# A change to a kernel

A Trainium2 kernel in raw Bass. Each change is traced through the code before it is run; then its result is given, and at the end why.

## The inputs

From the reference program:

~~~python
kernel_name = 'mk_vit_tower_d1_tok_img512_r4_b161ea'
~~~

The reference program's inputs, by name, type and shape:

~~~text
x: float32 [16, 3, 112, 112]
L0_tok_W_patch: float32 [768, 128]
L0_tok_b_patch: float32 [128]
L0_tok_pos_embed: float32 [1, 49, 128]
L0_tok_W_coord: float32 [128, 8]
L0_tok_b_coord: float32 [8]
L0_tok_W_spinor: float32 [128, 4]
L0_tok_b_spinor: float32 [4]
L0_tok_W_embed: float32 [8, 128]
L0_tok_b_embed: float32 [128]
L0_tok_ln_gamma: float32 [128]
L0_tok_ln_beta: float32 [128]
L0_tok_W_out: float32 [128, 128]
L0_tok_b_out: float32 [128]
L0_attn_Wq: float32 [128, 128]
L0_attn_bq: float32 [128]
L0_attn_Wk: float32 [128, 128]
L0_attn_bk: float32 [128]
L0_attn_Wv: float32 [128, 128]
L0_attn_bv: float32 [128]
L0_attn_gn_w: float32 [128]
L0_attn_gn_b: float32 [128]
L0_attn_gamma: float32 []
L0_ffn_Wr: float32 [128, 64]
L0_ffn_sWg: float32 [2, 128, 128]
L0_ffn_sWu: float32 [2, 128, 128]
L0_ffn_sWd: float32 [2, 128, 128]
L0_ffn_Wg: float32 [64, 128, 128]
L0_ffn_Wu: float32 [64, 128, 128]
L0_ffn_Wd: float32 [64, 128, 128]
~~~

## The kernel

This version passes the check below. Parts that the changes do not touch are left out, as marked.

~~~python
from contextlib import ExitStack
import numpy as np
import concourse.bass as bass
from concourse import mybir
ALU = mybir.AluOpType
ACT = mybir.ActivationFunctionType
AX = mybir.AxisListType
F32 = mybir.dt.float32
F32R = mybir.dt.float32r
BATCH, CHANNELS, IMG, PATCH = 16, 3, 112, 16
GRID = IMG // PATCH
SEQ = GRID * GRID
TOKENS = BATCH * SEQ
DIM = 128
PDIM = CHANNELS * PATCH * PATCH
KCHUNKS = PDIM // 128
COORD, SPINOR = 8, 4
CS = COORD + SPINOR
HEADS = 8
HD = DIM // HEADS
EXPERTS, SHARED, TOPK = 64, 2, 6
ALL_EXPERTS = EXPERTS + SHARED
EPS = 1e-5
PAIR = 2 * SEQ
PAIRS = TOKENS // PAIR
HALF = TOKENS // 2
QUAD = PAIRS // 2
BITS = 6
SENT = 8
WCOLS = 3 * DIM
STEP = 3
# ... lines 32 to 45 stand in the diff
    keep = same & (diff >= 0)
    cpair = np.zeros((PAIR, PAIR + 2 * BITS * PAIR), np.float32)
    cpair[:, 0:PAIR] = same
    for b in range(BITS):
        bit = (np.maximum(diff, 0) >> b) & 1
        mask = keep if b == 0 else np.ones_like(keep)
        cpair[:, PAIR * (1 + b):PAIR * (2 + b)] = bit * mask
        cpair[:, PAIR * (1 + BITS + b):PAIR * (2 + BITS + b)] = (1 - bit) * mask
    return c128, cpair
def build(nc, patches, w_patch, pos, cols, bias_cs, rows, small_w, embed_w, gamma, c128_d, cpair_d,
          experts_w, out):
    with ExitStack() as ctx:
        def sb(name, shape, dt=F32):
            return ctx.enter_context(nc.sbuf_tensor(name, shape, dt))
        def sem(name):
# ... lines 61 to 67 stand in the diff
        rowv = sb("rowv", [PAIR, 4, DIM])
        smallw = sb("smallw", [128, CS + 4 * DIM + EXPERTS])
# ... lines 70 to 89 stand in the diff
        tB = sb("tB", [128, TOKENS])
# ... lines 91 to 111 stand in the diff
        prob = sb("prob", [PAIR, PAIRS, EXPERTS + SENT])
        gate = sb("gate", [PAIR, PAIRS, EXPERTS])
        repl = v_tok[:, :, :].rearrange("p c n -> p (c n)")[:, 0:PAIRS * (EXPERTS + SENT)].rearrange(
            "p (c n) -> p c n", c=PAIRS)
        top8 = sb("top8", [PAIR, PAIRS, 8])
        r_stat = sb("r_stat", [PAIR, 4, PAIRS])
        x_hi = sb("x_hi", [128, TOKENS], F32R)
        x_lo = sb("x_lo", [128, TOKENS], F32R)
        w_hi = sb("w_hi", [128, STEP, WCOLS], F32R)
        w_lo = sb("w_lo", [128, STEP, WCOLS], F32R)
        gate_bc = sb("gate_bc", [128, STEP, TOKENS])
        weighted = gate_bc[0:PAIR, :, :].rearrange("p a n -> p (a n)")[:, 0:PAIRS * DIM].rearrange("p (c n) -> p c n", c=PAIRS)
        hid_hi = sb("hid_hi", [128, RING, HALF], F32R)
        hid_lo = sb("hid_lo", [128, RING, HALF], F32R)
        ps = ctx.enter_context(nc.psum_tensor("ps", [128, 8, 512], F32))
        def wide(j, b, m=128):
            return ps[0:m, 4 * j + b, 0:HALF]
        def tall(c, b, n=DIM):
            return ps[0:PAIR, 4 * (c // QUAD) + b, (c % QUAD) * n:(c % QUAD + 1) * n]
        def talls(j, b, n=DIM):
            return ps[0:PAIR, 4 * j + b, 0:QUAD * n].rearrange("p (c n) -> p c n", n=n)
        def turned(c, bank, m=128):
            return ps[0:m, bank, (c % QUAD) * PAIR:(c % QUAD + 1) * PAIR]
        def qs(j):
            return slice(j * QUAD, (j + 1) * QUAD)
        def hs(j):
            return slice(j * HALF, (j + 1) * HALF)
# ... lines 139 to 145 stand in the diff
        gates_stored = sem("gates_stored")
        gate_in = [sem(f"gate_in{k}") for k in range(STEP)]
        out_stored = sem("out_stored")
        p_embed = sem("p_embed")
# ... lines 150 to 152 left out
        p_bias = sem("p_bias")
        p_h = sem("p_h")
        p_turn1 = sem("p_turn1")
        p_q = sem("p_q")
        p_k = sem("p_k")
        p_v = sem("p_v")
        p_score = sem("p_score")
        p_attn = sem("p_attn")
        p_gmean = sem("p_gmean")
        p_gvar = sem("p_gvar")
        p_turn2 = sem("p_turn2")
# ... lines 164 to 169 stand in the diff
        a_sq = sem("a_sq")
        a_turn1 = sem("a_turn1")
        a_q = sem("a_q")
        a_k = sem("a_k")
        a_gmean = sem("a_gmean")
        a_gsq = sem("a_gsq")
        a_xhi = sem("a_xhi")
        a_y2T = sem("a_y2T")
# ... lines 178 to 185 stand in the diff
        g_half = sem("g_half")
        v_prep = sem("v_prep")
        v_x = sem("v_x")
        v_cs = sem("v_cs")
# ... lines 190 to 200 stand in the diff
        v_gsum = sem("v_gsum")
        v_cen = sem("v_cen")
# ... lines 203 to 208 stand in the diff
        pool_chain = sem("pool_chain")
        gu_hi_ready = sem("gu_hi_ready")
# ... lines 211 to 215 left out
        silu_ready = sem("silu_ready")
        gated_ready = sem("gated_ready")
# ... lines 218 to 224 stand in the diff
        gu_cols, dn_cols = slice(0, 2 * DIM), slice(2 * DIM, WCOLS)
        def raw(e, cols):
# ... lines 227 to 232 left out
                return
            eng.wait_ge(s, value)
# ... lines 235 to 243 stand in the diff
                    sp.dma_start(smallw[:], small_w).then_inc(in_small, 16)
                    sp.dma_start(embw[:], embed_w).then_inc(in_small, 16)
            sp.dma_start(c128[:], c128_d).then_inc(in_const, 16)
            sp.dma_start(rowv[:], rows.broadcast_to([PAIR, 4, DIM])).then_inc(in_const, 16)
            sp.dma_start(gam[:, 0:1], gamma.broadcast_to([PAIR, 1])).then_inc(in_const, 16)
            sp.dma_start(cpair[:], cpair_d).then_inc(in_const, 16)
            n = ALL_EXPERTS // WLOADS
            for g in range(WLOADS):
                sp.dma_start(raw_w[:, g * n:(g + 1) * n, :], experts_w[:, g * n:(g + 1) * n, :]).then_inc(in_experts, 16)
            def load_gate(e, k):
                sp.dma_start(gate_bc[:, k, :], gates_dram[bass.ds(e, 1), :].broadcast_to([128, TOKENS])).then_inc(gate_in[k], 16)
            for j in range(2):
                sp.wait_ge(v_gateT, j + 1)
                sp.dma_start(gates_dram[SHARED:, hs(j)], gateT[:, hs(j)]).then_inc(gates_stored, 16)
            sp.wait_ge(gates_stored, 32)
            sp.wait_ge(v_h2, 2)
            for e in range(SHARED, STEP):
                load_gate(e, e)
            with sp.Fori(1, ROUNDS) as t:
                for k in range(STEP):
                    sp.wait_ge(gated_ready, UNITS * t - UNITS + 2 * k + 2)
                    load_gate(STEP * t + k, k)
            for j in range(2):
                sp.wait_ge(fin_ready, j + 1)
                sp.dma_start(out[:, hs(j)], tC[:, hs(j)]).then_inc(out_stored, 16)
            sp.wait_ge(out_stored, 32)
        @block.gpsimd
        def _(pool):
            steps = [0]
            def link(ins):
                steps[0] += 1
                ins.then_inc(pool_chain, 1)
                pool.wait_ge(pool_chain, steps[0])
# ... lines 277 to 310 stand in the diff
            def rounds(t, first):
                for u in range(UNITS):
# ... lines 313 to 320 left out
                    nc.gpsimd.tensor_tensor(gated[:, k, :], silu[:, k, :], gate_bc[:, u // 2, hs(u % 2)],
                                            ALU.mult).then_inc(gated_ready, 1)
# ... lines 323 to 325 left out
        @block.scalar
        def _(act):
# ... lines 328 to 366 stand in the diff
                nc.scalar.activation(g_mean[:, j * gh:(j + 1) * gh], ps[0:PAIR, 4 * j, 0:gh], ACT.Copy,
                                     scale=1.0 / (SEQ * HD)).then_inc(a_gmean, 1)
# ... lines 369 to 378 stand in the diff
                copy(x_hi[:, hs(j)], wide(j, 3), a_xhi)
            def router_exp(j):
                act.wait_ge(v_logit, j + 1)
                nc.scalar.activation(prob[:, qs(j), 0:EXPERTS], gate[:, qs(j), :], ACT.Exp).then_inc(a_exp, 1)
            def residual(j):
                act.wait_ge(p_resT, j + 1)
# ... lines 385 to 395 stand in the diff
            def gate_up_hi(e, k):
                at_least(act, up_ready, 2 * e - 2 * STEP + 2)
                nc.scalar.activation(w_hi[:, k, gu_cols], raw(e, gu_cols), ACT.Copy).then_inc(gu_hi_ready, 1)
            def down_hi(e, k):
                at_least(act, down_done, 2 * e - 2 * STEP + 2)
                nc.scalar.activation(w_hi[:, k, dn_cols], raw(e, dn_cols), ACT.Copy).then_inc(dn_hi_ready, 1)
            gate_up_hi(0, 0)
# ... lines 403 to 408 stand in the diff
                at_least(act, down_done, n - RING + 1)
                nc.scalar.activation(hid_hi[:, k, :], ps[:, 2 * k + 1, 0:HALF], ACT.Copy).then_inc(hid_hi_ready, 1)
            def rounds(t, first, final):
                for u in range(UNITS):
# ... lines 413 to 415 left out
                    nc.scalar.activation(silu[:, u % RING, :], ps[:, 2 * (u % RING), 0:HALF], ACT.Silu).then_inc(silu_ready, 1)
# ... lines 417 to 428 left out
        def _(dve):
            steps = [0]
            def link(ins):
                steps[0] += 1
                ins.then_inc(dve_chain, 1)
                dve.wait_ge(dve_chain, steps[0])
# ... lines 435 to 465 stand in the diff
                link(last)
# ... lines 467 to 497 stand in the diff
                                        ALU.add).then_inc(v_v, 1)
# ... lines 499 to 509 stand in the diff
            def by_head(ap):
                return ap.rearrange("p c (h d) -> p (c h) d", d=HD)
            def over_head(t, j):
                return t[:, j * gh:(j + 1) * gh].unsqueeze(2).broadcast_to([PAIR, gh, HD])
            def group_sum(j):
                dve.wait_ge(p_attn, QUAD * (j + 1))
                nc.vector.tensor_reduce(g_sum[:, j * gh:(j + 1) * gh], by_head(talls(j, 1)), AX.X,
                                        ALU.add).then_inc(v_gsum, 1)
            def group_center(j):
# ... lines 519 to 527 stand in the diff
                                        AX.X, ALU.add).then_inc(v_gsum, 1)
            def group_var(j):
                dve.wait_ge(p_gvar, j + 1)
# ... lines 531 to 543 stand in the diff
                nc.vector.tensor_tensor(h_tok[:, qs(j), :], h_tok[:, qs(j), :], weighted[:, qs(j), :],
# ... lines 545 to 553 stand in the diff
                                        ALU.subtract).then_inc(v_xlo, 1)
            over_experts = [PAIR, QUAD, EXPERTS]
            def over(i, j):
                return r_stat[:, i, qs(j)].unsqueeze(2).broadcast_to(over_experts)
            def router_max(j):
                dve.wait_ge(p_logit, j + 1)
                link(nc.vector.tensor_reduce(r_stat[:, 0, qs(j)], talls(j, 2, EXPERTS), AX.X, ALU.max))
                nc.vector.tensor_tensor(gate[:, qs(j), :], talls(j, 2, EXPERTS), over(0, j), ALU.subtract).then_inc(v_logit, 1)
            def router_top(j):
                probs = prob[:, qs(j), 0:EXPERTS]
                dve.wait_ge(a_exp, j + 1)
                link(nc.vector.tensor_reduce(r_stat[:, 1, qs(j)], probs, AX.X, ALU.add))
                link(nc.vector.reciprocal(r_stat[:, 2, qs(j)], r_stat[:, 1, qs(j)]))
                dve.wait_ge(g_prep, 1)
                link(nc.vector.tensor_tensor(probs, probs, over(2, j), ALU.mult))
                for c in range(j * QUAD, (j + 1) * QUAD):
                    last = nc.vector.max(top8[:, c, :], prob[:, c, :])
                link(last)
                link(nc.vector.memset(top8[:, qs(j), TOPK:], -1.0))
                for c in range(j * QUAD, (j + 1) * QUAD):
                    last = nc.vector.match_replace(repl[:, c, :], top8[:, c, :], prob[:, c, :], -2.0)
                link(last)
                link(nc.vector.tensor_reduce(r_stat[:, 0, qs(j)], top8[:, qs(j), 0:TOPK], AX.X, ALU.add))
                link(nc.vector.reciprocal(r_stat[:, 3, qs(j)], r_stat[:, 0, qs(j)]))
                link(nc.vector.scalar_tensor_tensor(out=gate[:, qs(j), :], in0=repl[:, qs(j), 0:EXPERTS], scalar=-1.5,
                                                    in1=probs, op0=ALU.is_lt, op1=ALU.mult))
                nc.vector.tensor_tensor(gate[:, qs(j), :], gate[:, qs(j), :], over(3, j), ALU.mult).then_inc(v_gate, 1)
# ... lines 581 to 591 stand in the diff
            group_center(0)
            decayed(QUAD + 2)
            group_squares(0)
# ... lines 595 to 611 stand in the diff
                at_least(dve, up_ready, 2 * e - 2 * STEP + 2)
                nc.vector.tensor_tensor(w_lo[:, k, gu_cols], raw(e, gu_cols), w_hi[:, k, gu_cols].bitcast(F32),
# ... lines 614 to 621 left out
            router_max(1)
            router_top(1)
# ... lines 624 to 629 left out
            def rounds(t, first, final):
                for u in range(UNITS):
# ... lines 632 to 635 left out
                    nc.vector.tensor_tensor(up, up, gated[:, k, :], ALU.mult).then_inc(hid_ready, 1)
# ... lines 637 to 648 left out
            for j in range(2):
                dve.wait_ge(down_done, UNITS * ROUNDS - 1 + j)
                nc.vector.tensor_tensor(tC[:, hs(j)], ps[:, 6 + j, 0:HALF], tA[:, hs(j)], ALU.add).then_inc(fin_ready, 1)
# ... lines 652 to 689 stand in the diff
                pe.wait_ge(a_turn1, j + 1)
                mm(wide(j, 0), w_q, tA[:, hs(j)], start=True, stop=True).then_inc(p_q, 1)
                mm(wide(j, 1), w_k, tA[:, hs(j)], start=True, stop=True).then_inc(p_k, 1)
                for c in range(j * QUAD, (j + 1) * QUAD):
# ... lines 694 to 700 stand in the diff
                    pe.wait_ge(a_k, j + 1)
                for g in range(2):
# ... lines 703 to 714 stand in the diff
                gh = HEADS * QUAD
                pe.wait_ge(v_gsum, n)
                mm(ps[0:PAIR, 4 * j + b, 0:gh], same_image, g_sum[:, j * gh:(j + 1) * gh], start=True, stop=True).then_inc(s, 1)
            def turn_normalised(j):
                pe.wait_ge(v_norm2, j + 1)
                turn(j, 4 * j + 3, n_tok, p_turn2)
            def logits(j):
                pe.wait_ge(a_y2T, j + 1)
                for c in range(j * QUAD, (j + 1) * QUAD):
                    ins = mm(tall(c, 2, EXPERTS), tB[:, pr(c)], w_router, start=True, stop=True)
                ins.then_inc(p_logit, 1)
            def residual(j):
                pe.wait_ge(g_sumres, j + 1)
                turn(j, 4 * j + 1, h_tok, p_resT)
# ... lines 729 to 738 stand in the diff
            scores(QUAD + 2)
            attend(QUAD + 1)
            group_total(2, 0, 2, p_gvar)
            scores(QUAD + 3)
            attend(QUAD + 2)
            attend(QUAD + 3)
# ... lines 745 to 757 left out
            def down(t, u, first, last):
# ... lines 759 to 765 left out
                split_product(ps[:, 6 + u % 2, 0:HALF], w_hi[:, e, 2 * DIM:], w_lo[:, e, 2 * DIM:], hid_hi[:, k, :],
                              hid_lo[:, k, :], first, last).then_inc(down_done, 1)
            def unit(t, u, between):
# ... lines 769 to 773 left out
                split_product(ps[:, 2 * k, 0:HALF], w_hi[:, e, 0:DIM], w_lo[:, e, 0:DIM], x_hi[:, hs(u % 2)],
                              x_lo[:, hs(u % 2)], True, True).then_inc(gate_ready, 1)
# ... lines 776 to 778 left out
                split_product(ps[:, 2 * k + 1, 0:HALF], w_hi[:, e, DIM:2 * DIM], w_lo[:, e, DIM:2 * DIM],
                              x_hi[:, hs(u % 2)], x_lo[:, hs(u % 2)], True, True).then_inc(up_ready, 1)
# ... lines 781 to 793 left out
                down(ROUNDS - 1, u, False, True)
# ... lines 795 to 801 stand in the diff
    a = {k.replace("L0_", ""): np.asarray(v) for k, v in inputs.items()}
    c128, cpair = layout_constants()
    x = a["x"].reshape(BATCH, CHANNELS, GRID, PATCH, GRID, PATCH).transpose(1, 3, 5, 0, 2, 4)
    embed = np.zeros((CS, 2 * DIM), np.float32)
    embed[0:COORD, 0:DIM] = a["tok_W_embed"]
    embed[COORD:, DIM:] = 1.0
# ... lines 808 to 814 stand in the diff
                          a["attn_bk"]], axis=1),
        "bias_cs": np.concatenate([a["tok_b_coord"], a["tok_b_spinor"]])[:, None],
        "rows": np.stack([a["tok_b_out"], a["attn_bv"], a["attn_gn_w"], a["attn_gn_b"]])[None],
        "small_w": np.concatenate([a["tok_W_coord"], a["tok_W_spinor"], a["tok_W_out"], a["attn_Wq"].T, a["attn_Wk"].T,
                                   a["attn_Wv"].T, a["ffn_Wr"]], axis=1),
        "embed_w": embed,
        "gamma": a["attn_gamma"].reshape(1, 1),
        "c128": c128,
        "cpair": cpair,
        "experts_w": np.concatenate(gates_up, axis=2).transpose(1, 0, 2),
# ... lines 825 to 835 left out
~~~

## The check

Each version is built for the chip and then run in the instruction-level simulator with its race detector on. The run must end, and the outputs must be finite and agree with the reference within bounds. A version can fail by a data race, a semaphore race, a deadlock, NaN or inf, wrong values, a read of memory that it has not written, or a refusal by the build. The simulator fills memory that was never written with NaN and refuses most reads of bytes that still belong to an earlier tile.

## Change 1, to the kernel above

~~~diff
--- before.py
+++ after.py
@@ -32,14 +32,15 @@
 ROUNDS = ALL_EXPERTS // STEP
 UNITS = 2 * STEP
 RING = 3
+ATTN_BUFS = 3
 LAG = 3
 WLOADS = 6
 def layout_constants():
-    c128 = np.zeros((128, 128 + 128 + HEADS + 1), np.float32)
+    c128 = np.zeros((128, 128 + 128 + 2 + 1), np.float32)
     c128[:, 0:128] = np.eye(128)
     c128[:, 128:256] = np.eye(128) - 1.0 / 128
-    c128[:, 256:256 + HEADS] = np.arange(128)[:, None] // HD == np.arange(HEADS)[None, :]
-    c128[:, 256 + HEADS] = 1.0 / 128
+    c128[:, 256:258] = np.arange(128)[:, None] // HD % 2 == np.arange(2)[None, :]
+    c128[:, 258] = 1.0 / 128
     tok = np.arange(PAIR)
     same = tok[:, None] // SEQ == tok[None, :] // SEQ
     diff = tok[None, :] - tok[:, None]
@@ -61,7 +62,7 @@
             return ctx.enter_context(nc.semaphore(name))
         gates_dram = nc.dram_tensor("gates_dram", [ALL_EXPERTS, TOKENS], F32, kind="Internal").ap()
         raw_w = sb("raw_w", [128, ALL_EXPERTS, WCOLS])
-        c128 = sb("c128", [128, 256 + HEADS + 1])
+        c128 = sb("c128", [128, 256 + 2 + 1])
         cpair = sb("cpair", [PAIR, PAIR * (1 + 2 * BITS)])
         colv = sb("colv", [128, 6])
         csb = sb("csb", [CS, 1])
@@ -70,20 +71,22 @@
         embw = sb("embw", [CS, 2 * DIM])
         posT = sb("posT", [128, SEQ])
         gam = sb("gam", [PAIR, BITS])
+        warm = sb("warm", [1, 1])
         ident = c128[:, 0:128]
         center = c128[:, 128:256]
-        head_mask = c128[:, 256:256 + HEADS]
-        mean_col = c128[:, 256 + HEADS:257 + HEADS]
+        parity_mask = c128[:, 256:258]
+        mean_col = c128[:, 258:259]
         same_image = cpair[:, 0:PAIR]
         b_patch, b_embed, ln_gamma, ln_beta, bq, bk = (colv[:, i:i + 1] for i in range(6))
         b_out, bv, gn_w, gn_b = (rowv[:, i, :] for i in range(4))
         w_cs = smallw[:, 0:CS]
         w_out, w_q, w_k, w_v = (smallw[:, CS + i * DIM:CS + (i + 1) * DIM] for i in range(4))
         w_router = smallw[:, CS + 4 * DIM:]
-        big = sb("big", [128, 8 * TOKENS])
-        pat = big[:, 0:KCHUNKS * TOKENS].rearrange("p (k t) -> p k t", k=KCHUNKS)
-        wpat = big[:, KCHUNKS * TOKENS:KCHUNKS * TOKENS + PDIM].rearrange("p (k n) -> p k n", k=KCHUNKS)
-        q_blk = big[:, :].rearrange("p (h t) -> p h t", h=HEADS)
+        big = sb("big", [128, KCHUNKS * TOKENS + PDIM])
+        pat = big[:, 0:KCHUNKS * TOKENS].rearrange("p (j k t) -> p j k t", j=2, k=KCHUNKS)
+        wpat = big[:, KCHUNKS * TOKENS:].rearrange("p (k n) -> p k n", k=KCHUNKS)
+        q_par = big[:, 0:2 * TOKENS].rearrange("p (h t) -> p h t", h=2)
+        attn = big[0:PAIR, 2 * TOKENS:(2 + ATTN_BUFS) * TOKENS].rearrange("p (r t) -> p r t", r=ATTN_BUFS)
         silu, gated = (big[:, i * RING * HALF:(i + 1) * RING * HALF].rearrange("p (r n) -> p r n", r=RING)
                        for i in range(2))
         tA = sb("tA", [128, TOKENS])
@@ -91,21 +94,21 @@
         tC = sb("tC", [128, TOKENS])
         w_og = sb("w_og", [128, DIM])
         beta_bc = sb("beta_bc", [128, PAIR])
-        bq_mask = sb("bq_mask", [128, HEADS])
+        bq_mask = sb("bq_mask", [128, 2])
         h_tok = sb("h_tok", [PAIR, PAIRS, DIM])
         n_tok = sb("n_tok", [PAIR, PAIRS, DIM])
         v_tok = sb("v_tok", [PAIR, PAIRS, DIM])
         out_bias = sb("out_bias", [PAIR, DIM])
         decay = sb("decay", [PAIR, PAIR])
         dfac = sb("dfac", [PAIR, PAIR])
-        attn = sb("attn", [PAIR, 2, HEADS * PAIR])
-        cs_val, cs_sq = attn[0:CS, 0, :], attn[0:CS, 1, :]
-        gateT = attn[0:EXPERTS, 0, :]
+        narrow = sb("narrow", [EXPERTS, 2, TOKENS])
+        cs_val, cs_sq = narrow[0:CS, 0, :], narrow[0:CS, 1, :]
+        gateT = narrow[:, 0, :]
         stat = sb("stat", [PAIR, PAIRS, 6])
         mv = sb("mv", [PAIR, PAIRS, 2])
         var_eps = sb("var_eps", [PAIR, 3, PAIRS])
         rstd = sb("rstd", [PAIR, 3, PAIRS])
-        half_neg = sb("half_neg", [PAIR, PAIRS])
+        half_neg = sb("half_neg", [PAIR, HEADS * QUAD])
         g_sum = sb("g_sum", [PAIR, HEADS * PAIRS])
         g_mean = sb("g_mean", [PAIR, HEADS * PAIRS])
         g_rstd = sb("g_rstd", [PAIR, HEADS * PAIRS])
@@ -139,7 +142,7 @@
         def pr(c):
             return slice(c * PAIR, (c + 1) * PAIR)
         in_w = sem("in_w")
-        in_patch = [sem(f"in_patch{k}") for k in range(KCHUNKS)]
+        in_patch = [[sem(f"in_patch{j}{p}") for p in range(KCHUNKS // 2)] for j in range(2)]
         in_small = sem("in_small")
         in_const = sem("in_const")
         in_experts = sem("in_experts")
@@ -164,6 +167,7 @@
         p_logit = sem("p_logit")
         p_resT = sem("p_resT")
         p_gateT = sem("p_gateT")
+        a_warm = sem("a_warm")
         a_cs = sem("a_cs")
         a_man = sem("a_man")
         a_bq = sem("a_bq")
@@ -178,8 +182,8 @@
         a_exp = sem("a_exp")
         a_resT = sem("a_resT")
         g_prep = sem("g_prep")
-        g_decay = sem("g_decay")
-        g_pow = sem("g_pow")
+        g_pow = [sem(f"g_pow{i}") for i in range(3)]
+        g_groot = sem("g_groot")
         g_res = sem("g_res")
         g_ones = sem("g_ones")
         g_sumres = sem("g_sumres")
@@ -190,11 +194,11 @@
         v_q = sem("v_q")
         v_h = sem("v_h")
         v_norm2 = sem("v_norm2")
-        v_wt = sem("v_wt")
+        g_wt = sem("g_wt")
         v_enh = sem("v_enh")
         v_xc = sem("v_xc")
         v_bias = sem("v_bias")
-        v_var = sem("v_var")
+        v_var = [sem(f"v_var{i}") for i in range(3)]
         v_norm = sem("v_norm")
         v_v = sem("v_v")
         v_mask = sem("v_mask")
@@ -203,6 +207,8 @@
         v_h2 = sem("v_h2")
         v_xlo = sem("v_xlo")
         v_logit = sem("v_logit")
+        g_gam = sem("g_gam")
+        v_decay = sem("v_decay")
         v_gate = sem("v_gate")
         v_gateT = sem("v_gateT")
         dve_chain = sem("dve_chain")
@@ -218,7 +224,6 @@
         hid_ready = sem("hid_ready")
         hid_hi_ready = sem("hid_hi_ready")
         hid_lo_ready = sem("hid_lo_ready")
-        a_gsd = sem("a_gsd")
         v_gvar = sem("v_gvar")
         down_done = sem("down_done")
         fin_ready = sem("fin_ready")
@@ -235,9 +240,10 @@
         @block.sync
         def _(sp):
             sp.dma_start(wpat, w_patch).then_inc(in_w, 16)
-            for k in range(KCHUNKS):
-                sp.dma_start(pat[:, k, :], patches[:, k, :]).then_inc(in_patch[k], 16)
-                if k == 0:
+            for j in range(2):
+                for p in range(KCHUNKS // 2):
+                    sp.dma_start(pat[:, j, 2 * p:2 * p + 2, :], patches[:, j, 2 * p:2 * p + 2, :]).then_inc(in_patch[j][p], 16)
+                if j == 0:
                     sp.dma_start(colv[:], cols).then_inc(in_small, 16)
                     sp.dma_start(posT[:], pos).then_inc(in_small, 16)
                     sp.dma_start(csb[:], bias_cs).then_inc(in_small, 16)
@@ -277,34 +283,46 @@
             nc.gpsimd.memset(half_neg[:], -0.5).then_inc(g_half, 1)
             nc.gpsimd.memset(prob[:, :, EXPERTS:], -1.0).then_inc(g_prep, 1)
             pool.wait_ge(in_const, 64)
-            for b in range(1, BITS):
+            for b in range(1, BITS - 1):
                 link(nc.gpsimd.tensor_tensor(gam[:, b:b + 1], gam[:, b - 1:b], gam[:, b - 1:b], ALU.mult))
-            for b in range(BITS):
-                bit = cpair[:, PAIR * (1 + b):PAIR * (2 + b)]
-                nbit = cpair[:, PAIR * (1 + BITS + b):PAIR * (2 + BITS + b)]
-                dst = decay[:] if b == 0 else dfac[:]
-                link(nc.gpsimd.tensor_scalar(dst, bit, gam[:, b:b + 1], None, ALU.mult))
-                link(nc.gpsimd.tensor_tensor(dst, dst, nbit, ALU.add))
-                if b:
-                    link(nc.gpsimd.tensor_tensor(decay[:], decay[:], dfac[:], ALU.mult))
+            b = BITS - 1
+            nc.gpsimd.tensor_tensor(gam[:, b:b + 1], gam[:, b - 1:b], gam[:, b - 1:b], ALU.mult).then_inc(g_gam, 1)
             pool.wait_ge(g_half, 1)
-            def inverse_root(n, stage, j):
-                pool.wait_ge(v_var, n)
+            def inverse_root(stage, j):
+                pool.wait_ge(v_var[stage], j + 1)
                 nc.gpsimd.tensor_tensor(rstd[:, stage, qs(j)], var_eps[:, stage, qs(j)], half_neg[:, 0:QUAD],
-                                        ALU.pow).then_inc(g_pow, 1)
-            inverse_root(1, 0, 0)
-            inverse_root(2, 0, 1)
-            inverse_root(3, 1, 0)
-            inverse_root(4, 1, 1)
-            for j in range(2):
+                                        ALU.pow).then_inc(g_pow[stage], 1)
+            gh = HEADS * QUAD
+            def shifted_residual(j):
                 pool.wait_ge(v_norm, j + 1)
                 nc.gpsimd.tensor_tensor(h_tok[:, qs(j), :], h_tok[:, qs(j), :],
                                         gn_b.unsqueeze(1).broadcast_to([PAIR, QUAD, DIM]), ALU.add).then_inc(g_res, 1)
-            for j in range(2):
-                inverse_root(5 + j, 2, j)
+            def group_gain(j):
+                pool.wait_ge(v_cen, j + 1)
+                nc.gpsimd.tensor_tensor(weighted[:, qs(j), :], n_tok[:, qs(j), :],
+                                        gn_w.unsqueeze(1).broadcast_to([PAIR, QUAD, DIM]), ALU.mult).then_inc(g_wt, 1)
+            def group_root(j):
+                pool.wait_ge(v_gvar, j + 1)
+                nc.gpsimd.tensor_tensor(g_rstd[:, j * gh:(j + 1) * gh], g_sum[:, j * gh:(j + 1) * gh], half_neg[:],
+                                        ALU.pow).then_inc(g_groot, 1)
+            def residual_sum(j):
                 pool.wait_ge(v_norm2, j + 1)
                 nc.gpsimd.tensor_tensor(h_tok[:, qs(j), :], h_tok[:, qs(j), :], n_tok[:, qs(j), :],
                                         ALU.add).then_inc(g_sumres, 1)
+            inverse_root(0, 0)
+            inverse_root(1, 0)
+            inverse_root(0, 1)
+            inverse_root(1, 1)
+            shifted_residual(0)
+            shifted_residual(1)
+            group_gain(0)
+            group_root(0)
+            inverse_root(2, 0)
+            group_gain(1)
+            residual_sum(0)
+            group_root(1)
+            inverse_root(2, 1)
+            residual_sum(1)
             pool.wait_ge(v_h2, 2)
             nc.gpsimd.memset(gate_bc[:, 0:SHARED, :], 1.0).then_inc(g_ones, 1)
             pool.wait_ge(g_ones, 1)
@@ -328,39 +346,40 @@
             def copy(out_ap, in_ap, s):
                 nc.scalar.activation(out_ap, in_ap, ACT.Copy).then_inc(s, 1)
             act.wait_ge(in_small, 80)
-            for j in range(2):
+            nc.scalar.activation(warm[:], csb[0:1, :], ACT.Exp).then_inc(a_warm, 1)
+            def spinor_square(j):
                 act.wait_ge(p_cs, j + 1)
                 nc.scalar.activation(cs_sq[:, hs(j)], wide(j, 1, CS), ACT.Square, bias=csb[:, 0:1]).then_inc(a_cs, 1)
-            for j in range(2):
+            def manifold(j):
                 act.wait_ge(p_man, 2 * j + 1)
                 nc.scalar.activation(tB[:, hs(j)], wide(j, 2), ACT.Identity, bias=b_embed).then_inc(a_man, 1)
-            for j in range(2):
+            def centred_square(j):
                 act.wait_ge(p_center, j + 1)
                 act.wait_ge(v_enh, j + 1)
                 nc.scalar.activation(tB[:, hs(j)], wide(j, 0), ACT.Square).then_inc(a_sq, 1)
-            act.wait_ge(in_const, 64)
-            nc.scalar.activation(bq_mask[:], head_mask, ACT.Copy, scale=bq).then_inc(a_bq, 1)
-            act.wait_ge(a_bq, 1)
-            def masked_query(j, h):
-                nc.scalar.activation(q_blk[:, h, hs(j)], wide(j, 0), ACT.Identity, bias=bq_mask[:, h:h + 1],
-                                     scale=head_mask[:, h:h + 1]).then_inc(a_q, 1)
+            def masked_query(j):
+                act.wait_ge(p_q, j + 1)
+                nc.scalar.activation(q_par[:, 0, hs(j)], wide(j, 0), ACT.Identity, bias=bq_mask[:, 0:1],
+                                     scale=parity_mask[:, 0:1]).then_inc(a_q, 1)
             def keys(j):
                 act.wait_ge(p_k, j + 1)
                 nc.scalar.activation(tB[:, hs(j)], wide(j, 1), ACT.Identity, bias=bk).then_inc(a_k, 1)
-            act.wait_ge(p_turn1, 1)
-            copy(tA[:, hs(0)], wide(0, 3), a_turn1)
-            act.wait_ge(p_q, 1)
-            masked_query(0, 0)
-            masked_query(0, 1)
-            keys(0)
-            act.wait_ge(p_turn1, 2)
-            copy(tA[:, hs(1)], wide(1, 3), a_turn1)
-            masked_query(0, 2)
-            masked_query(0, 3)
-            act.wait_ge(p_q, 2)
-            for h in range(HEADS // 2):
-                masked_query(1, h)
-            keys(1)
+            def turned_input(j):
+                act.wait_ge(p_turn1, j + 1)
+                copy(tA[:, hs(j)], wide(j, 3), a_turn1)
+            spinor_square(0)
+            manifold(0)
+            centred_square(0)
+            spinor_square(1)
+            manifold(1)
+            centred_square(1)
+            act.wait_ge(in_const, 64)
+            nc.scalar.activation(bq_mask[:], parity_mask, ACT.Copy, scale=bq).then_inc(a_bq, 1)
+            act.wait_ge(a_bq, 1)
+            for j in range(2):
+                turned_input(j)
+                masked_query(j)
+                keys(j)
             gh = HEADS * QUAD
             def group_mean(j):
                 act.wait_ge(p_gmean, j + 1)
@@ -369,10 +388,6 @@
             def group_square(j):
                 act.wait_ge(v_cen, j + 1)
                 nc.scalar.activation(v_tok[:, qs(j), :], n_tok[:, qs(j), :], ACT.Square).then_inc(a_gsq, 1)
-            def group_root(j):
-                act.wait_ge(v_gvar, j + 1)
-                nc.scalar.activation(g_mean[:, j * gh:(j + 1) * gh], g_sum[:, j * gh:(j + 1) * gh],
-                                     ACT.Sqrt).then_inc(a_gsd, 1)
             def normalised(j):
                 act.wait_ge(p_turn2, j + 1)
                 copy(tB[:, hs(j)], wide(j, 3), a_y2T)
@@ -385,11 +400,9 @@
                 copy(tA[:, hs(j)], wide(j, 1), a_resT)
             group_mean(0)
             group_square(0)
-            group_root(0)
             normalised(0)
             group_mean(1)
             group_square(1)
-            group_root(1)
             residual(0)
             router_exp(0)
             act.wait_ge(in_experts, 16 * WLOADS)
@@ -403,6 +416,7 @@
             gate_up_hi(1, 1)
             normalised(1)
             router_exp(1)
+            nc.scalar.activation(warm[:], csb[0:1, :], ACT.Silu).then_inc(a_warm, 1)
             residual(1)
             def hidden_hi(n, k):
                 act.wait_ge(hid_ready, n + 1)
@@ -435,31 +449,39 @@
             dve.wait_ge(in_small, 80)
             nc.vector.tensor_scalar(w_og[:], w_out, ln_gamma, None, ALU.mult).then_inc(v_prep, 1)
             nc.vector.tensor_copy(beta_bc[:], ln_beta.broadcast_to([128, PAIR])).then_inc(v_prep, 1)
-            for j in range(2):
+            def embed(j):
                 dve.wait_ge(p_embed, j + 1)
                 nc.vector.scalar_tensor_tensor(
                     out=tA[:, hs(j)].rearrange("p (b s) -> p b s", s=SEQ),
                     in0=wide(j, 0).rearrange("p (b s) -> p b s", s=SEQ), scalar=b_patch,
                     in1=posT[:].unsqueeze(1).broadcast_to([128, BATCH // 2, SEQ]),
                     op0=ALU.add, op1=ALU.add).then_inc(v_x, 1)
-            for j in range(2):
+            def coordinates(j):
                 dve.wait_ge(a_cs, j + 1)
                 nc.vector.tensor_scalar(cs_val[:, hs(j)], wide(j, 1, CS), csb[:, 0:1], None, ALU.add).then_inc(v_cs, 1)
-            for j in range(2):
+            def enhance(j):
                 dve.wait_ge(a_man, j + 1)
                 dve.wait_ge(p_man, 2 * j + 2)
                 link(nc.vector.tensor_tensor(tC[:, hs(j)], wide(j, 3), tB[:, hs(j)], ALU.mult))
                 nc.vector.tensor_tensor(tC[:, hs(j)], tC[:, hs(j)], tA[:, hs(j)], ALU.add).then_inc(v_enh, 1)
-            for j in range(2):
+            def centred(j):
                 dve.wait_ge(a_sq, j + 1)
                 nc.vector.tensor_copy(tA[:, hs(j)], wide(j, 0)).then_inc(v_xc, 1)
-            dve.wait_ge(in_const, 64)
-            dve.wait_ge(p_bias, 1)
-            nc.vector.tensor_tensor(out_bias[:], ps[0:PAIR, 3, 0:DIM], b_out, ALU.add).then_inc(v_bias, 1)
-            for j in range(2):
+            def output_bias():
+                dve.wait_ge(in_const, 64)
+                dve.wait_ge(p_bias, 1)
+                nc.vector.tensor_tensor(out_bias[:], ps[0:PAIR, 3, 0:DIM], b_out, ALU.add).then_inc(v_bias, 1)
+            def enhanced_variance(j):
                 dve.wait_ge(p_h, j + 1)
                 nc.vector.tensor_scalar(var_eps[:, 0, qs(j)], ps[0:PAIR, 4 * j + 2, 0:QUAD], EPS, None,
-                                        ALU.add).then_inc(v_var, 1)
+                                        ALU.add).then_inc(v_var[0], 1)
+            def hidden_state(j):
+                dve.wait_ge(v_bias, 1)
+                dve.wait_ge(g_pow[0], j + 1)
+                for c in range(j * QUAD, (j + 1) * QUAD):
+                    last = nc.vector.scalar_tensor_tensor(out=h_tok[:, c, :], in0=tall(c, 1), scalar=rstd[:, 0, c:c + 1],
+                                                          in1=out_bias[:], op0=ALU.mult, op1=ALU.add)
+                last.then_inc(v_h, 1)
             def row_stats(stage, j):
                 for c in range(j * QUAD, (j + 1) * QUAD):
                     last = nc.vector.bn_stats(stat[:, c, :], h_tok[:, c, :])
@@ -467,31 +489,29 @@
                 for c in range(j * QUAD, (j + 1) * QUAD):
                     last = nc.vector.bn_aggr(mv[:, c, :], stat[:, c, :])
                 link(last)
-                nc.vector.tensor_scalar(var_eps[:, stage, qs(j)], mv[:, qs(j), 1], EPS, None, ALU.add).then_inc(v_var, 1)
+                nc.vector.tensor_scalar(var_eps[:, stage, qs(j)], mv[:, qs(j), 1], EPS, None, ALU.add).then_inc(v_var[stage], 1)
+            def first_stats(j):
+                dve.wait_ge(v_h, j + 1)
+                row_stats(1, j)
             def row_norm(stage, j, s):
+                dve.wait_ge(g_pow[stage], j + 1)
                 for c in range(j * QUAD, (j + 1) * QUAD):
                     last = nc.vector.tensor_scalar(n_tok[:, c, :], h_tok[:, c, :], mv[:, c, 0:1],
                                                    rstd[:, stage, c:c + 1], ALU.subtract, ALU.mult)
                 last.then_inc(s, 1)
-            dve.wait_ge(v_bias, 1)
-            for j in range(2):
-                dve.wait_ge(g_pow, j + 1)
-                for c in range(j * QUAD, (j + 1) * QUAD):
-                    last = nc.vector.scalar_tensor_tensor(out=h_tok[:, c, :], in0=tall(c, 1), scalar=rstd[:, 0, c:c + 1],
-                                                          in1=out_bias[:], op0=ALU.mult, op1=ALU.add)
-                last.then_inc(v_h, 1)
-                dve.wait_ge(v_h, j + 1)
-                row_stats(1, j)
-            for j in range(2):
-                dve.wait_ge(g_pow, 3 + j)
-                row_norm(1, j, v_norm)
+            def decay_matrix():
+                dve.wait_ge(g_gam, 1)
+                for b in range(BITS):
+                    bit = cpair[:, PAIR * (1 + b):PAIR * (2 + b)]
+                    nbit = cpair[:, PAIR * (1 + BITS + b):PAIR * (2 + BITS + b)]
+                    link(nc.vector.scalar_tensor_tensor(out=decay[:] if b == 0 else dfac[:], in0=bit,
+                                                        scalar=gam[:, b:b + 1], in1=nbit, op0=ALU.mult, op1=ALU.add))
+                    if b:
+                        link(nc.vector.tensor_tensor(decay[:], decay[:], dfac[:], ALU.mult))
             def masked_queries(j):
-                dve.wait_ge(a_bq, 1)
-                dve.wait_ge(a_q, HEADS // 2 * (j + 1))
-                for h in range(HEADS // 2, HEADS):
-                    ins = nc.vector.tensor_scalar(q_blk[:, h, hs(j)], wide(j, 0), head_mask[:, h:h + 1],
-                                                  bq_mask[:, h:h + 1], ALU.mult, ALU.add)
-                ins.then_inc(v_q, 1)
+                dve.wait_ge(a_q, j + 1)
+                nc.vector.tensor_scalar(q_par[:, 1, hs(j)], wide(j, 0), parity_mask[:, 1:2], bq_mask[:, 1:2],
+                                        ALU.mult, ALU.add).then_inc(v_q, 1)
             def values(j):
                 dve.wait_ge(p_v, j + 1)
                 nc.vector.tensor_tensor(v_tok[:, qs(j), :], talls(j, 2), bv.unsqueeze(1).broadcast_to([PAIR, QUAD, DIM]),
@@ -499,11 +519,11 @@
             def decayed(c):
                 for g in range(2):
                     dve.wait_ge(p_score, 2 * c + g + 1)
-                    if c >= 2:
-                        dve.wait_ge(p_attn, c - 1)
+                    if c >= ATTN_BUFS:
+                        dve.wait_ge(p_attn, c - ATTN_BUFS + 1)
                     w = HEADS // 2
                     nc.vector.tensor_tensor(
-                        attn[:, c % 2, g * HALF:(g + 1) * HALF].rearrange("p (h q) -> p h q", h=w),
+                        attn[:, c % ATTN_BUFS, g * HALF:(g + 1) * HALF].rearrange("p (h q) -> p h q", h=w),
                         ps[0:PAIR, score_bank(c, g), 0:HALF].rearrange("p (h q) -> p h q", h=w),
                         decay[:].unsqueeze(1).broadcast_to([PAIR, w, PAIR]), ALU.mult).then_inc(v_mask, 1)
             gh = HEADS * QUAD
@@ -519,9 +539,6 @@
                 dve.wait_ge(a_gmean, j + 1)
                 nc.vector.tensor_tensor(by_head(n_tok[:, qs(j), :]), by_head(talls(j, 1)), over_head(g_mean, j),
                                         ALU.subtract).then_inc(v_cen, 1)
-                dve.wait_ge(v_cen, j + 1)
-                nc.vector.tensor_tensor(weighted[:, qs(j), :], n_tok[:, qs(j), :],
-                                        gn_w.unsqueeze(1).broadcast_to([PAIR, QUAD, DIM]), ALU.mult).then_inc(v_wt, 1)
             def group_squares(j):
                 dve.wait_ge(a_gsq, j + 1)
                 nc.vector.tensor_reduce(g_sum[:, j * gh:(j + 1) * gh], by_head(v_tok[:, qs(j), :]),
@@ -531,13 +548,8 @@
                 nc.vector.tensor_scalar(g_sum[:, j * gh:(j + 1) * gh], ps[0:PAIR, 4 * j + 2, 0:gh], 1.0 / (SEQ * HD), EPS,
                                         ALU.mult, ALU.add).then_inc(v_gvar, 1)
             def group_apply(j):
-                v, m, r = (t[:, j * gh:(j + 1) * gh] for t in (g_sum, g_mean, g_rstd))
-                dve.wait_ge(a_gsd, j + 1)
-                link(nc.vector.reciprocal(r, m))
-                link(nc.vector.tensor_tensor(m, r, r, ALU.mult))
-                link(nc.vector.scalar_tensor_tensor(out=m, in0=m, scalar=-0.5, in1=v, op0=ALU.mult, op1=ALU.mult))
-                link(nc.vector.scalar_tensor_tensor(out=r, in0=m, scalar=1.5, in1=r, op0=ALU.add, op1=ALU.mult))
-                dve.wait_ge(v_wt, j + 1)
+                dve.wait_ge(g_groot, j + 1)
+                dve.wait_ge(g_wt, j + 1)
                 dve.wait_ge(g_res, j + 1)
                 link(nc.vector.tensor_tensor(by_head(weighted[:, qs(j), :]), by_head(weighted[:, qs(j), :]),
                                              over_head(g_rstd, j), ALU.mult))
@@ -545,9 +557,6 @@
                                         ALU.add).then_inc(v_h2, 1)
                 dve.wait_ge(v_h2, j + 1)
                 row_stats(2, j)
-            def normalise(j):
-                dve.wait_ge(g_pow, 5 + j)
-                row_norm(2, j, v_norm2)
             def input_lo(j):
                 dve.wait_ge(a_xhi, j + 1)
                 nc.vector.tensor_tensor(x_lo[:, hs(j)], wide(j, 3), x_hi[:, hs(j)].bitcast(F32),
@@ -581,11 +590,30 @@
             def gates_turned(j):
                 dve.wait_ge(p_gateT, j + 1)
                 nc.vector.tensor_copy(gateT[:, hs(j)], ps[0:EXPERTS, GATE_BANKS[j], 0:HALF]).then_inc(v_gateT, 1)
-            for j in range(2):
-                values(j)
-                masked_queries(j)
-            dve.wait_ge(pool_chain, POOL_DECAY)
-            for c in range(QUAD + 1):
+            embed(0)
+            coordinates(0)
+            enhance(0)
+            embed(1)
+            centred(0)
+            coordinates(1)
+            output_bias()
+            enhanced_variance(0)
+            enhance(1)
+            hidden_state(0)
+            centred(1)
+            first_stats(0)
+            enhanced_variance(1)
+            decay_matrix()
+            row_norm(1, 0, v_norm)
+            hidden_state(1)
+            first_stats(1)
+            masked_queries(0)
+            values(0)
+            row_norm(1, 1, v_norm)
+            decayed(0)
+            masked_queries(1)
+            values(1)
+            for c in range(1, QUAD + 1):
                 decayed(c)
             group_sum(0)
             decayed(QUAD + 1)
@@ -595,17 +623,17 @@
             group_var(0)
             decayed(QUAD + 3)
             group_apply(0)
+            row_norm(2, 0, v_norm2)
             group_sum(1)
-            normalise(0)
             group_center(1)
+            input_lo(0)
             group_squares(1)
-            input_lo(0)
+            router_max(0)
             group_var(1)
-            router_max(0)
+            router_top(0)
             group_apply(1)
-            router_top(0)
-            normalise(1)
             gates_turned(0)
+            row_norm(2, 1, v_norm2)
             input_lo(1)
             def gate_up_lo(e, k):
                 dve.wait_ge(gu_hi_ready, e + 1)
@@ -652,38 +680,54 @@
         @block.tensor
         def _(pe):
             mm = nc.tensor.matmul
-            pe.wait_ge(in_w, 16)
-            for k in range(KCHUNKS):
-                pe.wait_ge(in_patch[k], 16)
-                for j in range(2):
-                    ins = mm(wide(j, 0), wpat[:, k, :], pat[:, k, hs(j)], start=(k == 0), stop=(k == KCHUNKS - 1))
-                    if k == KCHUNKS - 1:
-                        ins.then_inc(p_embed, 1)
-            pe.wait_ge(in_small, 80)
-            for j in range(2):
+            def embed(j, k):
+                if k % 2 == 0:
+                    pe.wait_ge(in_patch[j][k // 2], 16)
+                ins = mm(wide(j, 0), wpat[:, k, :], pat[:, j, k, :], start=(k == 0), stop=(k == KCHUNKS - 1))
+                if k == KCHUNKS - 1:
+                    ins.then_inc(p_embed, 1)
+            def coordinates(j):
                 pe.wait_ge(v_x, j + 1)
                 mm(wide(j, 1, CS), w_cs, tA[:, hs(j)], start=True, stop=True).then_inc(p_cs, 1)
-            for j in range(2):
+            def manifold(j):
                 pe.wait_ge(v_cs, j + 1)
                 mm(wide(j, 2), embw[:, 0:DIM], cs_val[:, hs(j)], start=True, stop=True).then_inc(p_man, 1)
                 mm(wide(j, 3), embw[:, DIM:], cs_sq[:, hs(j)], start=True, stop=True).then_inc(p_man, 1)
-            pe.wait_ge(in_const, 64)
-            for j in range(2):
+            def centre(j):
                 pe.wait_ge(v_enh, j + 1)
                 mm(wide(j, 0), center, tC[:, hs(j)], start=True, stop=True).then_inc(p_center, 1)
-            pe.wait_ge(v_prep, 2)
-            mm(ps[0:PAIR, 3, 0:DIM], beta_bc[:], w_out, start=True, stop=True).then_inc(p_bias, 1)
-            for j in range(2):
+            def hidden_state(j):
                 pe.wait_ge(v_xc, j + 1)
                 for c in range(j * QUAD, (j + 1) * QUAD):
                     mm(tall(c, 1), tA[:, pr(c)], w_og[:], start=True, stop=True)
                     ins = mm(ps[0:PAIR, 4 * j + 2, c % QUAD:c % QUAD + 1], tB[:, pr(c)], mean_col, start=True, stop=True)
                 ins.then_inc(p_h, 1)
+            pe.wait_ge(in_w, 16)
+            for k in range(KCHUNKS):
+                embed(0, k)
+            pe.wait_ge(in_small, 80)
+            embed(1, 0)
+            embed(1, 1)
+            coordinates(0)
+            embed(1, 2)
+            embed(1, 3)
+            manifold(0)
+            embed(1, 4)
+            embed(1, 5)
+            pe.wait_ge(in_const, 64)
+            centre(0)
+            pe.wait_ge(v_prep, 2)
+            mm(ps[0:PAIR, 3, 0:DIM], beta_bc[:], w_out, start=True, stop=True).then_inc(p_bias, 1)
+            coordinates(1)
+            hidden_state(0)
+            manifold(1)
+            centre(1)
+            hidden_state(1)
             def turn(j, bank, src, s, m=128):
                 for c in range(j * QUAD, (j + 1) * QUAD):
                     ins = nc.tensor.transpose(turned(c, bank, m), src[:, c, :], ident[0:PAIR, 0:PAIR])
                 ins.then_inc(s, 1)
-            for j in range(2):
+            def attention_inputs(j):
                 pe.wait_ge(v_norm, j + 1)
                 pe.wait_ge(v_bias, 1)
                 turn(j, 4 * j + 3, n_tok, p_turn1)
@@ -694,7 +738,7 @@
                     ins = mm(tall(c, 2), tA[:, pr(c)], w_v, start=True, stop=True)
                 ins.then_inc(p_v, 1)
             def scores(c):
-                j, w = c // QUAD, HEADS // 2
+                j = c // QUAD
                 if c % QUAD == 0:
                     pe.wait_ge(v_v, j + 1)
                     pe.wait_ge(v_q, j + 1)
@@ -703,12 +747,15 @@
                     i = 2 * (c % QUAD) + g
                     if i >= 3:
                         pe.wait_ge(v_mask, 2 * QUAD * j + i - 2)
-                    mm(ps[0:PAIR, score_bank(c, g), 0:HALF], tB[:, pr(c)], q_blk[:, g * w:(g + 1) * w, pr(c)],
-                       start=True, stop=True).then_inc(p_score, 1)
+                    for i in range(2):
+                        rows_ = slice((2 * g + i) * 2 * HD, (2 * g + i + 1) * 2 * HD)
+                        ins = mm(ps[0:PAIR, score_bank(c, g), i * 2 * PAIR:(i + 1) * 2 * PAIR], tB[rows_, pr(c)],
+                                 q_par[rows_, :, pr(c)], start=True, stop=True)
+                    ins.then_inc(p_score, 1)
             def attend(c):
                 pe.wait_ge(v_mask, 2 * c + 2)
                 for h in range(HEADS):
-                    ins = mm(tall(c, 1)[:, h * HD:(h + 1) * HD], attn[:, c % 2, h * PAIR:(h + 1) * PAIR],
+                    ins = mm(tall(c, 1)[:, h * HD:(h + 1) * HD], attn[:, c % ATTN_BUFS, h * PAIR:(h + 1) * PAIR],
                              v_tok[:, c, h * HD:(h + 1) * HD], start=True, stop=True)
                 ins.then_inc(p_attn, 1)
             def group_total(n, j, b, s):
@@ -729,10 +776,12 @@
             def gates(j):
                 pe.wait_ge(v_gate, j + 1)
                 turn(j, GATE_BANKS[j], gate, p_gateT, EXPERTS)
-            for c in range(QUAD + 1):
+            attention_inputs(0)
+            scores(0)
+            attention_inputs(1)
+            for c in range(1, QUAD + 1):
                 scores(c)
-                if c:
-                    attend(c - 1)
+                attend(c - 1)
             scores(QUAD + 1)
             group_total(1, 0, 0, p_gmean)
             attend(QUAD)
@@ -795,7 +844,6 @@
 GATE_BANKS = (0, 7)
 def score_bank(c, g):
     return 4 * (c // QUAD) + (3, 0, 2)[(2 * (c % QUAD) + g) % 3]
-POOL_DECAY = (BITS - 1) + 2 + 3 * (BITS - 1)
 def kernel(**inputs):
     import concourse.bacc as bacc
     from concourse.bass_utils import run_bass_kernel_spmd
@@ -808,7 +856,7 @@
     gates_up = [np.concatenate([a["ffn_sWg"], a["ffn_Wg"]]), np.concatenate([a["ffn_sWu"], a["ffn_Wu"]]),
                 np.concatenate([a["ffn_sWd"], a["ffn_Wd"]])]
     arrays = {
-        "patches": x.reshape(KCHUNKS, 128, TOKENS).transpose(1, 0, 2),
+        "patches": x.reshape(KCHUNKS, 128, 2, HALF).transpose(1, 2, 0, 3),
         "w_patch": a["tok_W_patch"].reshape(KCHUNKS, 128, DIM).transpose(1, 0, 2),
         "pos": a["tok_pos_embed"][0].T,
         "cols": np.stack([a["tok_b_patch"], a["tok_b_embed"], a["tok_ln_gamma"], a["tok_ln_beta"], a["attn_bq"],
~~~

### Trace

1. The diff in order.
- Constants: `ATTN_BUFS = 3`. The `c128` head mask of 8 columns becomes 2 parity columns, with `mean_col` at 258.
- Buffers: new `warm`. `big` becomes 6\*784+768 floats, split as `pat` (j,k,t), `wpat`, `q_par` and `attn` (3 slots). `narrow` now holds `cs_val`, `cs_sq` and `gateT`. `half_neg` is 32 wide.
- Semaphores: `in_patch[j][p]`, `g_pow` and `v_var` split per stage, `g_groot`, `g_wt`, `g_gam`, `a_warm`. `a_gsd`, `v_wt` and `g_decay` go.
- SP: six half-patch loads.
- Pool: the decay product leaves; group gain and group root arrive.
- ACT: interleaved halves, one masked query per half, no Sqrt, two warm activations.
- DVE: interleaved order, decay matrix, one masked query, three attn slots, new tail order.
- PE: interleaved order; `scores` issues two matmuls of 32 rows per bank.
- Host: `patches` layout follows; `POOL_DECAY` goes.

2. Sizes. SEQ=49, PAIR=98, PAIRS=8, QUAD=4, HALF=392, TOKENS=784. Old `big` plus `attn` took 6272+1568 floats; new `big` plus `narrow` takes 5472+1568. Small additions are 28 floats and 1 float, so space shrinks.

3. Patches. The host gives [128, 2, 6, 392] and `pat` has the same order. Does `embed(j,k)` read loaded data? k=0,2,4 wait on `in_patch[j][k // 2]`, whose load covers 2p and 2p+1. Yes, for k=0, 3 and 5 alike.

4. Overlays in `big`. `q_par` is 0:1568 and `attn` 1568:3920, both over `pat` (0:4704). The first `q_par` write waits `p_q` ≥ 1, issued by PE after every embed; the Trainium skill says MATMULs complete in program order. `attn` writes wait `p_score`, later still. `silu` 0:1176 and `gated` 1176:2352 overlay `q_par` and exactly attn slot 0 (1568:2352). Their writers follow `gate_ready`/`silu_ready`, from PE products after `attend(7)`. Closed for the reads.

5. `narrow`. `gateT` overwrites rows that `manifold` read long before; DVE has passed `p_man` by then. The partition count is 64 for gates and 12 for coordinates. Fits.

6. Front-end order, j=0 then j=1. Can PE block before DVE supplies it?
PE: `coordinates(0)` needs `v_x` 1; `manifold(0)` `v_cs` 1; `centre(0)` `v_enh` 1; `coordinates(1)` `v_x` 2; `hidden_state(0)` `v_xc` 1; `manifold(1)` `v_cs` 2; `centre(1)` `v_enh` 2.
DVE gives embed 0, coordinates 0, enhance 0, embed 1, centred 0, coordinates 1, variance 0, enhance 1. `embed(1)` needs PE k=5, which waits for no DVE count later than `v_cs` 1. ACT's `centred_square(0)` needs `p_center` 1, before it waits `p_cs` 2. No cycle.

7. Front-end banks. Bank 0 is rewritten by `centre(0)` after `v_enh` 1, past DVE's embed read. Bank 1: ACT squares, DVE waits `a_cs`, and PE rewrites it after `v_xc` 1. Bank 3: the bias product follows `v_enh` 1, and turns wait `v_bias`. Bank 2: the variance read reaches PE through `v_var[0]`, `g_pow[0]` and finally `v_norm` 1. Ordered.

8. Per-stage counts. Pool runs (0,0), (1,0), (0,1), (1,1), each waiting `v_var[stage]` ≥ j+1. DVE's `hidden_state(0)` takes `g_pow[0]` 1, `row_norm(1,0)` takes `g_pow[1]` 1, `hidden_state(1)` takes `g_pow[0]` 2. With the split, each value is still unambiguous.

9. Decay. `gam` 1..4 are linked; column 5 increments `g_gam`. DVE waits for it, having passed `in_const` 64. Each write to `decay` or `dfac` is linked, so the reader in `decayed(0)` sees the finished product. Value bit\*g+nbit is unchanged.

10. Attention slots. `decayed(3)` waits `p_attn` 1, `decayed(7)` waits `p_attn` 5, exactly `attend(c-3)`. `decayed(0)` and `(2)` need none. For j=0 the score banks are 3,0 / 2,3 / 0,2 / 3,0; `scores(1)` g=1 waits `v_mask` 1 for bank 3. DVE and PE are ordered there.

11. Score algebra. For g=1, i=1, rows are 96:128, heads 6 and 7. `q_par[rows_, :, pr(c)]` is [32,2,98], 196 columns; parity 0 keeps head 6, parity 1 head 7. Output lands at 196:392, local heads 2 and 3. Values are right, and start partitions 0/32/64/96 are legal.

12. Does anything order the two products against each other? g=0 of `scores(0)` issues i=0 with `tB[0:32]` to `ps[0:98, 3, 0:196]`, then i=1 with `tB[32:64]` to `ps[0:98, 3, 196:392]`. Only the second carries `then_inc(p_score, 1)`, and no wait sits between. The contraction start fixes the row tile: 0 then 32. The Trainium skill's PSUM page states that different row tiles may not access one bank at the same time, that software must synchronise them, and that such writes in one bank and quadrant raise `PSUM_COLLISION`. Its TensorE page says matmuls of different row groups run concurrently, starting about 4 ns apart; completing in order does not stop that overlap. Disjoint columns do not help. The old product used all 128 rows. This repeats in g=1 (rows 64, 96; bank 0) and in all 16 score groups.

13. Group path. `group_gain` writes `weighted` after `v_cen`; `group_apply` waits `g_wt` before reuse and before `row_norm(2,j)` rewrites `n_tok`. `group_root` reads `g_sum` after `v_gvar` and raises a positive variance to -0.5; all operands are SBUF, legal on Pool. `g_groot` guards `g_rstd`.

14. DVE tail. `router_top(0)` before `group_apply(1)` needs ACT `router_exp(0)`, behind `residual(0)`, behind `g_sumres` 1; Pool reaches that after `v_cen` 2, already given. `gates_turned(0)` now precedes `row_norm(2,1)`: PE would have to issue `gates(0)` before `turn_normalised(1)`. That order is in omitted lines and cannot be decided.

15. Warm activations read `csb` after `in_small` 80 and nothing reads `warm`. The Silu activation rewrites `warm` behind ACT's own wait `a_bq` 1, which an activation later than the Exp raises, so the two are harmless.

16. Weighing: ordering, aliases, counts and values hold wherever printed, save the undecidable position of `gates(0)`. The one visible fault is step 12, met at the first `scores(0)` on any schedule: two row tiles writing one bank and quadrant with nothing between them. The forecast is a PSUM bank conflict; a residual chance of passing remains if the detector treats queue order on PE as enough.

Verdict before the run: it fails with a data race (chance of passing: 42 in 100).

### Result

The version failed with a data race.

~~~text
PsumBankConflict: PSUM bank conflict (core 0): PE WRITE(ps) and the earlier PE WRITE(ps) both use PSUM bank 3, partitions 0-31, and nothing orders them: the earlier instruction is PE instruction #48 and engine PE is only synchronized with PE instructions through #47. PSUM collision: two Tensor Engine matmuls from different row tiles (stationary operands at SBUF partitions 0 and 32, tiling mode 32x128) write the same PSUM bank quadrant (partitions 0-97 and 0-97) without ordering. The PE array runs different row tiles of one tiling mode concurrently; on trn2 this is NRT error 1004 (PSUM_COLLISION) at 4 or more fp32 columns per matmul and silently wrong sums at 1-2 columns.
Prior Instruction I-1140 :  PE Matmult wait:S[a_k]>=1 out=[dt.float32@ps_set+1536:[[4096, 98], [1, 196]]] in=[dt.float32@big_set:[[5472, 32], [784, 2], [1, 98]], dt.float32@tB_set:[[784, 32], [1, 98]]] start_tensor_calc=True stop_tensor_calc=True tile_size=(32, 128) tile_position=(0, 0) 
Current Instruction I-1141 :  PE Matmult out=[dt.float32@ps_set+1732:[[4096, 98], [1, 196]]] in=[dt.float32@big_set+175104:[[5472, 32], [784, 2], [1, 98]], dt.float32@tB_set+25088:[[784, 32], [1, 98]]] start_tensor_calc=True stop_tensor_calc=True tile_size=(32, 128) tile_position=(32, 0)  update:S[p_score]++1
~~~

## Trying a fix

Step 12 found this fault: I-1140 and I-1141, PE instruction #48 and the next, are products i=0 and i=1 of `scores(0)`, g=0, stationary partitions 0 and 32, bank 3. The repair must order i=1 after completion of i=0 in all 16 groups, so `scores` is the place.

~~~diff
--- before.py
+++ after.py
@@ -160,4 +160,5 @@
         p_k = sem("p_k")
         p_v = sem("p_v")
+        p_tile = sem("p_tile")
         p_score = sem("p_score")
         p_attn = sem("p_attn")
@@ -749,8 +750,10 @@
                         pe.wait_ge(v_mask, 2 * QUAD * j + i - 2)
                     for i in range(2):
+                        if i:
+                            pe.wait_ge(p_tile, 2 * c + g + 1)
                         rows_ = slice((2 * g + i) * 2 * HD, (2 * g + i + 1) * 2 * HD)
                         ins = mm(ps[0:PAIR, score_bank(c, g), i * 2 * PAIR:(i + 1) * 2 * PAIR], tB[rows_, pr(c)],
                                  q_par[rows_, :, pr(c)], start=True, stop=True)
-                    ins.then_inc(p_score, 1)
+                        ins.then_inc(p_score if i else p_tile, 1)
             def attend(c):
                 pe.wait_ge(v_mask, 2 * c + 2)
~~~

Each i=0 product raises `p_tile`, and i=1 waits for exactly 2c+g+1, so the counts run 1 to 16 and only earlier PE work is awaited. `p_score` still rises once per group. Reuse of a bank by a later group is ordered through `v_mask`. The remaining risk is the PE tail in left-out lines: if `gates(0)` follows `turn_normalised(1)` there, the new DVE order deadlocks, and the first fault would have hidden it. Chance of passing: 82 in 100.

The patched version passed the check.

The run confirms that the `p_tile` wait ends the conflict and that the open tail does not deadlock; the patched version was not run on a chip. It cures the fault, giving up only the overlap of the two products in a group. "The repair must order i=1 after completion of i=0" is too strong: products of different row tiles could also go to different banks. The try left the place of `gates(0)` open, because those lines are left out.

## Why change 1 failed

The rule comes from the PSUM page of the Trainium skill: different row tiles of one tiling mode may not write one bank quadrant unless software orders them. Disjoint columns and completion in program order do not lift it. Before the change, one 128-row product wrote all the scores of a group, so no second row tile existed. The fault would also show on a chip: that page gives error 1004 at four or more fp32 columns, and each product here has 196.

The trace in hindsight. Step 12 decided it. Step 2 is false in one count: "Small additions are 28 floats and 1 float". `half_neg` grows from `PAIRS` = 8 to `HEADS * QUAD` = 32, which is 24 floats, plus 1 for `warm`; the conclusion that space shrinks stands. Step 4 rests partly on left-out lines for the writers of `silu` and `gated`. Step 14 left the place of `gates(0)` open. The patched version keeps `gates_turned(0)` before `row_norm(2, 1, v_norm2)` and passes, so in the simulator no deadlock follows from that order.

To carry over. When a change splits a matmul's contraction into row slices starting at different partitions, check which PSUM bank and quadrant each product writes. Two row tiles of one tiling mode writing one bank and quadrant need real ordering between them, even on disjoint columns and in one engine's queue.
